# A change to a kernel

A Trainium2 kernel in Tile. Each change is traced through the code before it is run; then its result is given, and at the end why.

## The inputs

From the reference program:

~~~python
kernel_name = 'mk_xattn_ffn_d2_seqx_r2_a0cdf3'
~~~

The reference program's inputs, by name, type and shape:

~~~text
x: float32 [2, 2048, 512]
ctx_1024: float32 [2, 128, 512]
mask_BxS2_bf0: bool [2, 128]
mask_1x1xSxS2_bk0: bool [1, 1, 2048, 128]
L0_xattn_Wq: float32 [512, 1024]
L0_xattn_Wk: float32 [512, 1024]
L0_xattn_Wv: float32 [512, 1024]
L0_xattn_Wo: float32 [1024, 512]
L0_xattn_ln_g: float32 [512]
L0_xattn_ln_b: float32 [512]
L0_ffn_clip_x: float32 [1]
L0_ffn_clip_down: float32 [1]
L0_ffn_w_gate: float32 [1408, 512]
L0_ffn_w_up: float32 [1408, 512]
L0_ffn_w_down: float32 [512, 1408]
L1_xattn_Wq: float32 [512, 512]
L1_xattn_bq: float32 [512]
L1_xattn_Wk: float32 [512, 512]
L1_xattn_bk: float32 [512]
L1_xattn_Wv: float32 [512, 512]
L1_xattn_bv: float32 [512]
L1_xattn_Wo: float32 [512, 512]
L1_xattn_bo: float32 [512]
L1_ffn_Wg: float32 [512, 512]
L1_ffn_bg: float32 [512]
L1_ffn_We: float32 [8, 512, 512]
L1_ffn_be: float32 [8, 512]
~~~

## The kernel

This version passes the check below. Parts that the changes do not touch are left out, as marked.

~~~python
import math
from contextlib import ExitStack
import numpy as np
import concourse.bass as bass
import concourse.tile as tile
from concourse import bass_isa, mybir
from concourse._compat import with_exitstack
from concourse.masks import make_identity
F32 = mybir.dt.float32
BF16 = mybir.dt.bfloat16
I32 = mybir.dt.int32
U32 = mybir.dt.uint32
U8 = mybir.dt.uint8
I8 = mybir.dt.int8
AF = mybir.ActivationFunctionType
ALU = mybir.AluOpType
AX = mybir.AxisListType
PSUM = bass.MemoryType.PSUM
DRAM = bass.MemoryType.DRAM
P = 128
B, S, T, D = 2, 2048, 128, 512
ND = D // P
NT = B * S // P
TPB = S // P
H0, DH0 = 16, 64
E0 = H0 * DH0
NG = H0 // 4
GROK = 30.0
H1, DH1 = 16, 32
I = 1408
NI = I // P
NE = 8
EPS = 1e-5
DX = D + 4
NTA = 22
NJA = NTA - (NE - 1)
NJB = NT - NJA + NE - 1
RAISE = 4.0
NOWHERE = float(2**20)
QMAX = 127.0
MAGIC = 12582912.0
MASKED = 1e-9
B0 = 256
NB0 = B0 // P
BF = 512
NBF = BF // P
B1 = 256
NB1 = B1 // P
@with_exitstack
def two_layers(ctx: ExitStack, tc: tile.TileContext, a, out):
# ... lines 51 to 53 left out
    const = ctx.enter_context(tc.tile_pool(name="const", bufs=1))
    xres = ctx.enter_context(tc.tile_pool(name="xres", bufs=1))
    small = ctx.enter_context(tc.tile_pool(name="small", bufs=4))
    dram = ctx.enter_context(tc.tile_pool(name="dram", bufs=1, space=DRAM))
    def load(dst, src):
        nc.sync.dma_start(out=dst, in_=src)
    ident = const.tile([P, P], F32, name="ident")
    make_identity(nc, ident)
    minus_half = const.tile([P, 1], F32, name="minus_half")
    nc.vector.memset(minus_half, -0.5)
    raised = const.tile([P, 1], F32, name="raised")
    nc.vector.memset(raised, 0.0)
    nc.vector.memset(raised[:1, :], RAISE)
    xw = [xres.tile([P, DX], F32, name=f"x{n}") for n in range(NT)]
    xs = [x[:, :D] for x in xw]
    def variance(x):
        st = small.tile([P, nc.vector.BN_STATS_DIM], F32, name="st")
        nc.vector.bn_stats(out=st, in_=x)
        mv = small.tile([P, nc.vector.BN_AGGR_DIM], F32, name="mv")
        nc.vector.bn_aggr(out=mv, in_=st)
        return mv
    def rsqrt_eps(dst, var):
        ve = small.tile([P, 1], F32, name="ve")
        nc.vector.tensor_scalar(ve, var, EPS, None, ALU.add)
        nc.gpsimd.tensor_tensor(dst, ve, minus_half, ALU.pow)
    def center(dst, x, mean, scale):
        nc.vector.tensor_scalar(dst, x, mean, scale, ALU.subtract, ALU.mult)
    def norm(dst, x):
        mv = variance(x)
        r = small.tile([P, 1], F32, name="r")
        rsqrt_eps(r, mv[:, 1:2])
        center(dst, x, mv[:, 0:1], r)
    def transposed(psum, src, n=ND):
        pt = psum.tile([P, n, P], F32, name="pt", tag="m")
        for c in range(n):
            nc.tensor.transpose(pt[:, c, :], src[:, c * P : (c + 1) * P], ident)
        return pt
    ffd = ExitStack()
    ffdp = ffd.enter_context(tc.tile_pool(name="ffd", bufs=1, side="right"))
    wdT = ffdp.tile([P, NI, D], BF16, name="wdT")
    sd = ffdp.tile([P, ND], F32, name="sd")
    sdb = ffdp.tile([P, D], F32, name="sdb")
    hmax = ffdp.tile([P, NT // NBF * NI], F32, name="hmax")
    ffu = ExitStack()
    ffup = ffu.enter_context(tc.tile_pool(name="ffu", bufs=1, side="right"))
    wgT = ffup.tile([P, ND, I], BF16, name="wgT")
    wuT = ffup.tile([P, ND, I], BF16, name="wuT")
    sg = ffup.tile([P, NI], F32, name="sg")
    su = ffup.tile([P, NI], F32, name="su")
    identb = ffup.tile([P, P], BF16, name="identb")
    nc.vector.tensor_copy(identb, ident)
    ones = ffup.tile([P, P], F32, name="ones")
    nc.vector.memset(ones, 1.0)
    mean1 = ffup.tile([P, NT], F32, name="mean1")
    rstd1 = ffup.tile([P, NT], F32, name="rstd1")
    amax1 = ffup.tile([P, NT], F32, name="amax1")
    wqs = [pool.tile([P, 2, 2, D], F32, name=f"wq{i}") for i, pool in enumerate((ffdp, ffup))]
# ... lines 111 to 115 left out
    with ExitStack() as l0:
        w0 = l0.enter_context(tc.tile_pool(name="w0", bufs=1))
        psm = l0.enter_context(tc.tile_pool(name="psm", bufs=2, space=PSUM))
        psq = l0.enter_context(tc.tile_pool(name="psq", bufs=1, space=PSUM))
        pss = l0.enter_context(tc.tile_pool(name="pss", bufs=1, space=PSUM))
        kTe = w0.tile([P, NG, B * T], F32, name="kTe")
        kTo = w0.tile([P, NG, B * T], F32, name="kTo")
        vh = [w0.tile([P, H0, DH0], F32, name=f"vh{b}") for b in range(B)]
        lng = w0.tile([P, ND], F32, name="lng")
        lnb = w0.tile([P, ND], F32, name="lnb")
        pad = w0.tile([P, B], F32, name="pad")
        wo = w0.tile([P, E0 // P, D], F32, name="wo")
        wtmp = l0.enter_context(tc.tile_pool(name="wtmp", bufs=2))
        mid = l0.enter_context(tc.tile_pool(name="mid", bufs=2))
        order = [b * TPB + j * NB0 + t for j in range(TPB // NB0) for b in range(B) for t in range(NB0)]
        homes = order[-23:]
        cx = [xs[n] for n in homes[16:18]]
        kvT = [xs[n].rearrange("p (c t) -> p c t", c=2) for n in homes[18:20]]
        turns_k = [xs[n].rearrange("p (i b t) -> p i b t", i=2, b=B) for n in homes[20:22]]
        cosk, sink = (xs[homes[22]][:, i * T : (i + 1) * T] for i in range(2))
        padu = w0.tile([P, B], U8, name="padu")
        for b in range(B):
# ... lines 138 to 144 left out
        for name in ("L0_ffn_clip_x", "L0_ffn_clip_down"):
            clips[name] = w0.tile([P, 1], F32, name=f"clip_{name}")
            nc.scalar.dma_start(out=clips[name], in_=a[name].partition_broadcast(P))
        wk, wv = [], []
        for g in range(NG):
            wk.append([])
            for i in range(2):
                w = xs[homes[2 * g + i]]
                load(w, a["L0_xattn_Wk"][g, :, i * D : (i + 1) * D])
                wk[g].append(w.rearrange("p (c o f) -> p c o f", c=2, o=2))
        for n in order[:NB0]:
            load(xs[n], x_in[n])
        xnTs = {}
        def features_in(k):
            xnTs[k] = mid.tile([P, ND, B0], F32, name="xnT", bufs=3)
            load(xnTs[k], a["x_turned"][k // B, k % B])
        for c in range(ND):
            wv.append([])
            for f in range(E0 // D):
                w = xs[homes[8 + 2 * c + f]]
                load(w, a["L0_xattn_Wv"][c * P : (c + 1) * P, f * D : (f + 1) * D])
                wv[c].append(w)
        for i, w in enumerate(wqs):
            load(w, a["L0_xattn_Wq"][2 * i * P : 2 * (i + 1) * P].rearrange("(c p) o f -> p c o f", p=P))
        for n in order[NB0 : 2 * NB0]:
            load(xs[n], x_in[n])
        tabs = {}
        def tables_in(j):
            tabs[j] = []
            for name in ("rope_cos", "rope_sin"):
                tab = mid.tile([P, B0], F32, name=name)
                load(tab, a[name][:, j * B0 : (j + 1) * B0])
                tabs[j].append(tab)
        tables_in(0)
        load(wo, a["L0_xattn_Wo"].rearrange("(c p) f -> p c f", p=P))
        for n in order[2 * NB0 : -23]:
            load(xs[n], x_in[n])
        def context():
            mvs, rs = [], []
            for b in range(B):
                mvs.append(variance(cx[b]))
                rs.append(small.tile([P, 1], F32, name="r"))
# ... lines 187 to 189 left out
            for b in range(B):
                pt = transposed(psm, cx[b])
                for c in range(ND):
                    dst = kvT[c // 2][:, c % 2, b * T : (b + 1) * T]
                    if b == 0:
                        nc.scalar.activation(
                            dst, pt[:, c, :], AF.Identity, bias=lnb[:, c : c + 1], scale=lng[:, c : c + 1]
                        )
                    else:
                        nc.vector.tensor_scalar(
                            dst, pt[:, c, :], lng[:, c : c + 1], lnb[:, c : c + 1], ALU.mult, ALU.add
                        )
        def keys(g):
            pk = psm.tile([P, 2, B * T], F32, name="pk", tag="m")
# ... lines 204 to 209 left out
            for k, (par, tab) in enumerate(((0, cosk), (1, sink), (1, cosk), (0, sink))):
# ... lines 211 to 214 left out
                )
            nc.gpsimd.tensor_tensor(kTe[:, g, :].rearrange("p (b k) -> p b k", b=B), t[0], t[1], ALU.subtract)
            nc.gpsimd.tensor_tensor(kTo[:, g, :].rearrange("p (b k) -> p b k", b=B), t[2], t[3], ALU.add)
        def values(b, f):
            pv = psq.tile([P, D], F32, name="pv", tag="pw", bufs=NB0)
            for c in range(ND):
                nc.tensor.matmul(
                    pv, kvT[c // 2][:, c % 2, b * T : (b + 1) * T], wv[c][f], start=(c == 0), stop=(c == ND - 1)
                )
            h = D // DH0
            nc.scalar.copy(vh[b][:, f * h : (f + 1) * h, :], pv.rearrange("p (h e) -> p h e", e=DH0))
        def quantised(w, scale):
            cols = w.shape[1]
            am = small.tile([P, 1], F32, name="am")
            nc.vector.tensor_reduce(am, w, AX.X, ALU.max, apply_absolute_value=True)
            nc.vector.tensor_scalar(scale, am, 1.0 / QMAX, None, ALU.mult)
            inv = small.tile([P, 1], F32, name="inv")
            nc.vector.reciprocal(inv, scale)
            nc.vector.tensor_scalar(w, w, inv, MAGIC, ALU.mult, ALU.add)
            wb = wtmp.tile([P, cols], BF16, name=f"wb_{cols}", bufs=2 if cols == D else 1)
            nc.vector.tensor_scalar(wb, w, MAGIC, None, ALU.subtract)
            return wb
        def gate_up_in(name, i):
            w = wtmp.tile([P, D], F32, name="w_in", tag="w_in", bufs=1)
            load(w, a[name][i * P : (i + 1) * P, :])
            return w
        def gate_up(w, dst, scales, i):
            wb = quantised(w, scales[:, i : i + 1])
            def turn():
                nc.sync.dma_start(out=dst[:, :, i * P : (i + 1) * P], in_=wb, transpose=True)
            return turn
        def down_in(j):
            w = wtmp.tile([P, I], F32, name="w_down", tag="w_down", bufs=1)
            load(w, a["L0_ffn_w_down"][j * P : (j + 1) * P, :])
            return w
        def down(w, j):
            wb = quantised(w, sd[:, j : j + 1])
            def turn():
                nc.sync.dma_start(out=wdT[:, :, j * P : (j + 1) * P], in_=wb, transpose=True)
            return turn
        makes = [(gate_up_in, ("L0_ffn_w_gate", i), gate_up, (wgT, sg, i)) for i in range(NI)]
        makes += [(gate_up_in, ("L0_ffn_w_up", i), gate_up, (wuT, su, i)) for i in range(NI)]
# ... lines 257 to 261 left out
        stat_dram = dram.tile([len(blocks), NB0, 2, P], F32, name="stat_dram")
        sc = pss.tile([P, 4, 512], F32, name="sc")
        def normed(k):
            stats[k] = small.tile([P, NB0, 2], F32, name="stat")
            for t, n in enumerate(tiles[k]):
                mv = variance(xs[n])
                ve = small.tile([P, 1], F32, name="ve")
                nc.vector.tensor_scalar(ve, mv[:, 1:2], 1.0 + EPS, EPS * EPS, ALU.mult, ALU.add)
                nc.vector.tensor_copy(stats[k][:, t, 0:1], mv[:, 0:1])
                nc.gpsimd.tensor_tensor(stats[k][:, t, 1:2], ve, minus_half, ALU.pow)
            if k > 1:
                features_in(k)
                turned_in(k)
        def turned_in(k):
            nc.sync.dma_start(out=stat_dram[k].rearrange("t s p -> p (t s)"), in_=stats[k].rearrange("p t s -> p (t s)"))
            along[k] = mid.tile([P, NB0, 2, P], F32, name="along", bufs=1)
            load(along[k], stat_dram[k].partition_broadcast(P))
        def by_token(k, i, op, engine):
            x = xnTs[k].rearrange("p c (t q) -> p c t q", t=NB0)
            engine.tensor_tensor(x, x, along[k][:, :, i].unsqueeze(1).to_broadcast([P, ND, NB0, P]), op)
        def centered(k):
            by_token(k, 0, ALU.subtract, nc.gpsimd)
        def scaled(k):
            by_token(k, 1, ALU.mult, nc.vector)
        def first_blocks(k):
            xn = mid.tile([P, NB0, D], F32, name="xn", tag="xnT", bufs=3)
            for t, n in enumerate(tiles[k]):
                center(xn[:, t, :], xs[n], stats[k][:, t, 0:1], stats[k][:, t, 1:2])
            xnTs[k] = mid.tile([P, ND, B0], F32, name="xnT", bufs=3)
            def rest():
                for c0 in range(0, ND, 2):
                    pt = psm.tile([P, 2, B0], F32, name="pt", tag="m")
                    for c in range(2):
                        for t in range(NB0):
                            nc.tensor.transpose(
                                pt[:, c, t * P : (t + 1) * P], xn[:, t, (c0 + c) * P : (c0 + c + 1) * P], ident
                            )
                    affine(k, c0, pt)
            return rest
        def affine(k, c0, pt=None):
            for c in range(c0, c0 + 2):
                nc.scalar.activation(
                    xnTs[k][:, c, :], xnTs[k][:, c, :] if pt is None else pt[:, c - c0, :], AF.Identity, bias=lnb[:, c : c + 1], scale=lng[:, c : c + 1]
                )
        def queries(u, par):
            k, g = divmod(u, NG)
            j, b = blocks[k]
            if par == 0:
                if j not in tabs:
                    tables_in(j)
                ropes[u] = [mid.tile([P, B0], F32, name=f"rt{i}", bufs=1) for i in range(4)]
            pq, rt = psm.tile([P, B0], F32, name="pq", tag="m"), ropes[u]
            for c in range(ND):
                nc.tensor.matmul(
                    pq, wqs[c // 2][:, c % 2, par, g * P : (g + 1) * P], xnTs[k][:, c, :], start=(c == 0), stop=(c == ND - 1)
                )
            cos, sin = tabs[j]
            if par == 0:
                nc.vector.tensor_tensor(rt[0], pq, cos, ALU.mult)
                nc.vector.tensor_tensor(rt[1], pq, sin, ALU.mult)
                return
            qs[u] = [mid.tile([P, B0], F32, name=f"q{i}") for i in range(2)]
            nc.vector.tensor_tensor(rt[2], pq, sin, ALU.mult)
            nc.gpsimd.tensor_tensor(qs[u][0], rt[0], rt[2], ALU.subtract)
            nc.vector.tensor_tensor(rt[3], pq, cos, ALU.mult)
            nc.gpsimd.tensor_tensor(qs[u][1], rt[3], rt[1], ALU.add)
        def scores(u):
            k, g = divmod(u, NG)
# ... lines 330 to 337 left out
            prs[u] = pr = mid.tile([P, 4, B0], F32, name="pr")
            nc.scalar.activation(pr, sc[:, :, :B0], AF.Tanh, scale=1.0 / (math.sqrt(DH0) * GROK))
            nc.scalar.activation(pr, pr, AF.Exp, bias=pad[:, b : b + 1], scale=GROK)
            if j == 0:
                nc.gpsimd.affine_select(
# ... lines 343 to 345 left out
        def mixed(u):
            k, g = divmod(u, NG)
            b = blocks[k][1]
            atts[u] = mid.tile([P, 2, B0], F32, name="att")
            for at, lhs in enumerate((None, 0, 32)):
                for h in range(4):
                    nc.tensor.matmul(
                        sc[32 * h : 32 * h + 32, at, B0:],
                        ones[:, :32] if lhs is None else vh[b][:, 4 * g + h, lhs : lhs + 32],
                        prs[u][:, h, :], start=True, stop=True, tile_position=(0, 32 * h),
                    )
            rd = mid.tile([P, B0], F32, name="rd", bufs=1)
            nc.vector.reciprocal(rd, sc[:, 0, B0:])
            nc.vector.tensor_tensor(atts[u], sc[:, 1:3, B0:], rd.unsqueeze(1).to_broadcast([P, 2, B0]), ALU.mult)
        def projected(u, t):
            k, g = divmod(u, NG)
            if g == 0:
                pws[k, t] = psq.tile([P, D], F32, name="pw", tag="pw", bufs=NB0)
            pw = pws[k, t]
            for f in range(2):
                nc.tensor.matmul(
                    pw, atts[u][:, f, t * P : (t + 1) * P], wo[:, 2 * g + f, :],
                    start=(g == 0 and f == 0), stop=(g == NG - 1 and f == 1),
                )
        def finished(k, t):
            n = tiles[k][t]
            nc.vector.tensor_tensor(xs[n], xs[n], pws[k, t], ALU.add)
            mv = variance(xs[n])
            nc.vector.tensor_copy(mean1[:, n : n + 1], mv[:, 0:1])
            rsqrt_eps(rstd1[:, n : n + 1], mv[:, 1:2])
        def largest(k, t):
            n = tiles[k][t]
            xn = mid.tile([P, D], F32, name="xn1", bufs=1)
            center(xn, xs[n], mean1[:, n : n + 1], rstd1[:, n : n + 1])
            nc.vector.tensor_reduce(amax1[:, n : n + 1], xn, AX.X, ALU.max, apply_absolute_value=True)
        def steps_along(j):
            dg = wtmp.tile([P, P], F32, name="dg", bufs=1)
            nc.vector.tensor_scalar(dg, ident, sd[:, j : j + 1], None, ALU.mult)
            def rest():
                pd = psm.tile([P, P], F32, name="pdg", tag="m")
                nc.tensor.matmul(pd, ones, dg, start=True, stop=True)
                nc.scalar.copy(sdb[:, j * P : (j + 1) * P], pd)
            return rest
        turns, diags = {}, {}
        nblk = len(blocks)
        loaded = []
        E = mybir.EngineType
        with tc.manual_schedule(engines={E.PE, E.DVE, E.Activation, E.Pool}):
            context()
            for g in range(NG):
                keys(g)
                if g == 1:
                    normed(0)
                if g == 2:
                    turn = first_blocks(0)
# ... lines 401 to 405 left out
            values(1, 0)
            normed(1)
            queries(0, 1)
            values(1, 1)
            for n in homes:
                load(xs[n], x_in[n])
            queries(1, 0)
            queries(1, 1)
            for u in range(nu + 2):
# ... lines 415 to 423 left out
                if 0 < u <= nu:
                    mixed(u - 1)
                if u + 2 < nu:
                    queries(u + 2, 1)
# ... lines 428 to 460 left out
                if g == 0:
                    if 0 < k < nblk - 1:
                        scaled(k + 1)
                    if k + 2 < nblk:
                        normed(k + 2)
                if u == NG:
                    for name, clip in clips.items():
                        kept[name] = const.tile([P, 1], F32, name=f"kept_{name}")
# ... lines 469 to 475 left out
    sched = ctx.enter_context(ExitStack())
    sched.enter_context(tc.manual_schedule(engines={mybir.EngineType.PE}))
    x_dram = dram.tile([NT * P, DX], F32, name="x_dram")
    h_dram = dram.tile([NT, P, NI, P], F32, name="h_dram")
    l1 = ctx.enter_context(ExitStack())
    w1 = l1.enter_context(tc.tile_pool(name="w1", bufs=1, reuse_waits="tile"))
    at = l1.enter_context(ExitStack())
    wa = at.enter_context(tc.tile_pool(name="wa", bufs=1, reuse_waits="tile"))
    wq1 = wa.tile([P, ND, D], F32, name="wq1")
    wo1 = wa.tile([P, ND, D], F32, name="wo1")
    kT1 = wa.tile([P, ND, B * T], F32, name="kT1")
    v1 = [wa.tile([P, D], F32, name=f"v1_{b}") for b in range(B)]
    wgate = wa.tile([P, ND, D], F32, name="wgate")
    rowadd = w1.tile([P, D], F32, name="rowadd")
    bq = wa.tile([P, ND], F32, name="bq")
    bob = wa.tile([P, D], F32, name="bob")
    masks = wa.tile([P, TPB, T], U8, name="masks")
    ones1 = wa.tile([P, DH1], F32, name="ones1")
    def table(shape, pattern, base=0, channel=0, dtype=BF16):
        ti = w1.tile([P, *shape], I32, name="ti", tag="ti")
        nc.gpsimd.iota(ti, pattern=pattern, base=base, channel_multiplier=channel)
        t = w1.tile([P, *shape], dtype, name=f"t{len(tables)}")
        tables.append(t)
        nc.vector.tensor_copy(t, ti)
        return t
    tables = []
    iota_e = table([NE], [[1, NE]], dtype=F32)
# ... lines 503 to 506 left out
    before = w1.tile([P, P], BF16, name="before")
    nc.vector.memset(before, 1.0)
    nc.gpsimd.affine_select(
        out=before, in_=before, pattern=[[1, P]], compare_op=ALU.is_ge, fill=0.0, base=-1, channel_multiplier=-1
    )
    onesb = w1.tile([P, P], BF16, name="onesb")
    nc.vector.memset(onesb, 1.0)
    hot = w1.tile([P, NT, NE], BF16, name="hot")
    cum = w1.tile([P, NT + 1, NE], BF16, name="cum")
    nc.vector.memset(cum[:, 0, :], 0.0)
    def act_step(psum, name, column_maxima):
        m = small.tile([P, 1], F32, name="m")
        nc.vector.tensor_reduce(m, column_maxima, AX.X, ALU.max)
        mb = small.tile([P, P], F32, name="mb", bufs=1)
        nc.vector.tensor_copy(mb, m.to_broadcast([P, P]))
        pm = psum.tile([P, P], F32, name="pm", tag="m")
        nc.tensor.transpose(pm, mb, ident)
        gm = small.tile([P, 1], F32, name="gm")
        nc.vector.tensor_reduce(gm, pm, AX.X, ALU.max)
        step = const.tile([P, 1], F32, name=f"step_{name}")
        nc.vector.tensor_scalar(step, gm, kept[name], 1.0 / QMAX, ALU.mult, ALU.mult)
        inv = const.tile([P, 1], F32, name=f"inv_{name}")
        nc.vector.reciprocal(inv, step)
        return step, inv
    with ExitStack() as up:
        psm = up.enter_context(tc.tile_pool(name="psm_ff", bufs=2, space=PSUM))
        psg = up.enter_context(tc.tile_pool(name="psg_ff", bufs=3, space=PSUM))
        work = up.enter_context(tc.tile_pool(name="ffwork", bufs=3, reuse_waits="tile"))
        kv = up.enter_context(tc.tile_pool(name="kv1", bufs=1, reuse_waits="tile"))
        ctxT = kv.tile([P, ND, B * T], F32, name="ctxT")
        bk = kv.tile([P, ND], F32, name="bk")
        bvb = kv.tile([P, D], F32, name="bvb")
# ... lines 539 to 547 left out
        def keys(f):
            pk = psm.tile([P, B * T], F32, name="pk", tag="m")
            for c in range(ND):
                nc.tensor.matmul(
                    pk, wk1[:, c, f * P : (f + 1) * P], ctxT[:, c, :], start=(c == 0), stop=(c == ND - 1)
                )
            nc.scalar.activation(kT1[:, f, :], pk, AF.Identity, bias=bk[:, f : f + 1])
        def values(b):
            pv = psm.tile([P, D], F32, name="pv", tag="m")
            for c in range(ND):
                nc.tensor.matmul(
                    pv, ctxT[:, c, b * T : (b + 1) * T], wv1[:, c, :], start=(c == 0), stop=(c == ND - 1)
                )
            def rest():
                nc.scalar.copy(v1[b], pv)
                nc.gpsimd.tensor_tensor(v1[b], v1[b], bvb, ALU.add)
            return rest
        for f in range(2):
            keys(f)
        sx, isx = act_step(psm, "L0_ffn_clip_x", amax1)
        for f in range(2, ND):
            keys(f)
        rsx = kv.tile([P, NT], F32, name="rsx")
        nc.vector.tensor_scalar(rsx, rstd1, isx, None, ALU.mult)
        gsc = kv.tile([P, NI], F32, name="gsc")
        nc.vector.tensor_scalar(gsc, sg, sx, None, ALU.mult)
        usc = kv.tile([P, NI], F32, name="usc")
        nc.vector.tensor_scalar(usc, su, sx, None, ALU.mult)
        xqs, xqTs = {}, {}
        def quantised_x(n):
            xi = work.tile([P, D], I8, name="xi", bufs=2)
            center(xi, xs[n], mean1[:, n : n + 1], rsx[:, n : n + 1])
            xqs[n] = work.tile([P, D], BF16, name="xq", bufs=4)
            nc.vector.tensor_copy(xqs[n], xi)
        def turned_x(n):
            blk, t = divmod(n, NBF)
            if t == 0:
                xqTs[blk] = work.tile([P, ND, BF], BF16, name="xqT", bufs=2)
            if blk > 0:
                nc.sync.dma_start(out=xqTs[blk][:, :, t * P : (t + 1) * P], in_=xqs[n], transpose=True)
                return
            pt = psm.tile([P, ND, P], BF16, name="ptx", tag="m")
            for c in range(ND):
                nc.tensor.transpose(pt[:, c, :], xqs[n][:, c * P : (c + 1) * P], identb)
            nc.scalar.copy(xqTs[blk][:, :, t * P : (t + 1) * P], pt)
        for n in range(NBF):
            quantised_x(n)
# ... lines 595 to 599 left out
        vrow = kv.tile([nq, P], F32, name="vrow")
        load(vrow[: NE * ND, :], a["L1_ffn_be"].rearrange("e (q f) -> (e q) f", f=P))
        load(vrow[NE * ND :, :], a["L1_ffn_bg"].rearrange("(q f) -> q f", f=P))
        wrow = kv.tile([nq, ND, P], F32, name="wrow")
# ... lines 604 to 607 left out
        nc.vector.tensor_tensor(wrow[:, 0, :], wrow[:, 0, :], wrow[:, 1, :], ALU.add)
        nc.vector.tensor_scalar(vrow, vrow, 1.0 / (ND * RAISE), None, ALU.mult)
        nc.vector.scalar_tensor_tensor(vrow, wrow[:, 0, :], -1.0 / ND, vrow, ALU.mult, ALU.add)
        v_dram = dram.tile([NE + 1, D], F32, name="v_dram")
        nc.sync.dma_start(out=v_dram.rearrange("e (q f) -> (e q) f", f=P), in_=vrow)
        load(rowadd, v_dram[NE].partition_broadcast(P))
        for c in range(ND):
            nc.gpsimd.tensor_tensor(wgate[:, c, :], wgate[:, c, :], rowadd, ALU.add)
        for blk in range(NT // NBF):
            for i in range(NI):
                pg = psg.tile([P, BF], F32, name="pg")
                pu = psg.tile([P, BF], F32, name="pu")
                for w, dst in ((wgT, pg), (wuT, pu)):
                    for c in range(ND):
                        nc.tensor.matmul(
                            dst, w[:, c, i * P : (i + 1) * P], xqTs[blk][:, c, :],
                            start=(c == 0), stop=(c == ND - 1),
                        )
                gate = work.tile([P, BF], F32, name="gate")
                nc.scalar.activation(gate, pg, AF.Silu, scale=gsc[:, i : i + 1])
                h = work.tile([P, NBF, P], F32, name="h", bufs=4)
                hf = h.rearrange("p t q -> p (t q)")
                nc.vector.scalar_tensor_tensor(hf, pu, usc[:, i : i + 1], gate, ALU.mult, ALU.mult)
                col = blk * NI + i
                nc.vector.tensor_reduce(hmax[:, col : col + 1], hf, AX.X, ALU.max, apply_absolute_value=True)
                nc.sync.dma_start(
                    out=h_dram[blk * NBF : (blk + 1) * NBF, :, i, :].rearrange("t p q -> p t q"), in_=h
                )
                t, odd = divmod(i, 2)
                n = (blk + 1) * NBF + t
                if t < NBF and n < NT:
                    if odd == 0:
                        quantised_x(n)
                if i >= 3 and i % 2 == 1:
                    n = (blk + 1) * NBF + (i - 3) // 2
                    if n < NT:
                        turned_x(n)
            if blk == 1:
                load(h_first, h_dram[0])
        E = mybir.EngineType
        sched.close()
        sched.enter_context(tc.manual_schedule(engines={E.PE, E.DVE, E.Activation, E.Pool}))
        rest = values(0)
        sh, ish = act_step(psm, "L0_ffn_clip_down", hmax)
        rest()
        rest = values(1)
        nc.scalar.activation(hi_first, h_first, AF.Identity, scale=ish)
        nc.vector.tensor_scalar(sdb, sdb, sh, None, ALU.mult)
        rest()
    ffu.close()
    psm = l1.enter_context(tc.tile_pool(name="psm_l1", bufs=4, space=PSUM))
    pss = l1.enter_context(tc.tile_pool(name="pss_l1", bufs=1, space=PSUM))
    big = at.enter_context(tc.tile_pool(name="big1", bufs=1))
    mid = at.enter_context(tc.tile_pool(name="mid1", bufs=2))
    dwn = ExitStack()
    work = dwn.enter_context(tc.tile_pool(name="ffdown", bufs=2, side="right", reuse_waits="tile"))
    his, hbs = {0: hi_first}, {}
    def rounded(n):
        if 0 < n < NT:
            h = work.tile([P, NI, P], F32, name="hq", bufs=3)
            load(h, h_dram[n])
            his[n] = work.tile([P, NI, P], I8, name="hi")
            nc.scalar.activation(his[n], h, AF.Identity, scale=ish)
    def widened(n):
        if n < NT:
            hbs[n] = work.tile([P, NI, P], BF16, name="hb")
            nc.vector.tensor_copy(hbs[n], his[n])
    def down(n):
        py = psm.tile([P, D], F32, name="py", tag="m")
        for i in range(NI):
            nc.tensor.matmul(py, hbs[n][:, i, :], wdT[:, i, :], start=(i == 0), stop=(i == NI - 1))
        y = work.tile([P, D], F32, name="y")
        nc.vector.tensor_tensor(y, py, sdb, ALU.mult)
        nc.gpsimd.tensor_tensor(xs[n], xs[n], y, ALU.add)
    scs, xTs, qTs, keeps, ss_, sums, pTs_, os_ = {}, {}, {}, {}, {}, {}, {}, {}
    xn1s = {}
    def center_by(dst, x, mean, r):
        nc.vector.scalar_tensor_tensor(dst, x, mean, r.to_broadcast([P, D]), ALU.subtract, ALU.mult)
    def normed(n):
        mv = variance(xs[n])
        r = small.tile([P, 1], F32, name="r")
        rsqrt_eps(r, mv[:, 1:2])
        def rest():
            xn1s[n] = mid.tile([P, D], F32, name="xn1")
            center_by(xn1s[n], xs[n], mv[:, 0:1], r)
        return rest
    def turned1(n):
        blk, t = divmod(n, NB1)
        if t == 0:
            xTs[blk] = big.tile([P, ND, B1], F32, name="xT1")
        pt = transposed(psm, xn1s[n])
        nc.scalar.copy(xTs[blk][:, :, t * P : (t + 1) * P], pt)
    def queries(blk, fs):
        if blk not in qTs:
            qTs[blk] = mid.tile([P, ND, B1], F32, name="qT1")
        for f in fs:
            pq = psm.tile([P, B1], F32, name="pq", tag="m")
            for c in range(ND):
                nc.tensor.matmul(
                    pq, wq1[:, c, f * P : (f + 1) * P], xTs[blk][:, c, :], start=(c == 0), stop=(c == ND - 1)
                )
            nc.scalar.activation(
                qTs[blk][:, f, :], pq, AF.Identity, bias=bq[:, f : f + 1], scale=1.0 / math.sqrt(DH1)
            )
    def kept_keys(n):
        keeps[n] = mid.tile([P, T], F32, name="keep", bufs=1)
        nc.vector.tensor_scalar(keeps[n], masks[:, n % TPB, :], -1.0, 1.0, ALU.mult, ALU.add)
    def scores(n):
        b, qT, t = n // TPB, qTs[n // NB1], n % NB1
        sc = scs[n] = pss.tile([P, 4, 4, T], F32, name="sc1")
        for c in range(4):
            for r in range(4):
                rows = slice(32 * r, 32 * r + 32)
                nc.tensor.matmul(
                    sc[:, r, c, :], qT[rows, c, t * P : (t + 1) * P], kT1[rows, c, b * T : (b + 1) * T],
                    start=True, stop=True, tile_position=(32 * r, 0),
                )
        ss_[n] = []
        for half in range(2):
            s = big.tile([P, 8, T], F32, name=f"s1_{half}")
# ... lines 728 to 731 left out
            mx = small.tile([P, 8], F32, name="mx")
            nc.vector.tensor_reduce(mx, s, AX.X, ALU.max, negate=True)
            ss_[n].append((s, mx))
    def exponentials(n):
        sums[n] = small.tile([P, 16], F32, name="sums")
        for half, (s, mx) in enumerate(ss_[n]):
            for h in range(8):
                accum = {"accum_out": sums[n][:, 8 + h : 9 + h]} if half else {}
                nc.scalar.activation(s[:, h, :], s[:, h, :], AF.Exp, bias=mx[:, h : h + 1], **accum)
    def shares(n, half):
        s, sm = ss_[n][half][0], sums[n][:, 8 * half : 8 * half + 8]
        if half == 0:
            nc.vector.tensor_reduce(sm, s, AX.X, ALU.add)
        rs = small.tile([P, 8], F32, name="rs")
        nc.vector.reciprocal(rs, sm)
        nc.gpsimd.tensor_tensor(s, s, rs.unsqueeze(2).to_broadcast([P, 8, T]), ALU.mult)
    def turned(n):
        pTs_[n] = pTs = []
        for r in range(4):
            s = ss_[n][r // 2][0][:, 4 * (r % 2) : 4 * (r % 2) + 4, :]
            pt = transposed(psm, s.rearrange("p h k -> p (h k)"))
            nc.scalar.copy(s, pt)
            pTs.append(s)
    def mixed(n):
        b, pTs = n // TPB, pTs_[n]
        po = psm.tile([P, 4, P], F32, name="po1", tag="m")
        for c in range(4):
            for r in range(4):
                h = 4 * c + r
                nc.tensor.matmul(
                    po[32 * r : 32 * r + 32, c, :], v1[b][:, h * DH1 : (h + 1) * DH1], pTs[r][:, c, :],
                    start=True, stop=True, tile_position=(0, 32 * r),
                )
        os_[n] = mid.tile([P, 4, P], F32, name="oT", bufs=1)
        nc.scalar.copy(os_[n], po)
    def biased(n):
        nc.gpsimd.tensor_tensor(xs[n], xs[n], bob, ALU.add)
    def projected(n):
        pw = psm.tile([P, D], F32, name="pw1", tag="m")
        for c in range(ND):
            nc.tensor.matmul(pw, os_[n][:, c, :], wo1[:, c, :], start=(c == 0), stop=(c == ND - 1))
        nc.vector.tensor_tensor(xs[n], xs[n], pw, ALU.add)
    xn2, xn2T, pls, picks = {}, {}, {}, {}
    def normed2(n):
        mv = variance(xs[n])
        nc.vector.tensor_copy(xw[n][:, D : D + 1], mv[:, 0:1])
        r = xw[n][:, D + 1 : D + 2]
        rsqrt_eps(r, mv[:, 1:2])
        xn2[n] = mid.tile([P, D], F32, name="xn2", bufs=1)
        return lambda: center_by(xn2[n], xs[n], mv[:, 0:1], r)
    def turned2(n):
        pt = transposed(psm, xn2[n])
        xn2T[n] = mid.tile([P, ND, P], F32, name="xnT1", bufs=1)
        nc.scalar.activation(xn2T[n], pt, AF.Identity, bias=raised)
    def logits(n):
        pl = pls[n] = psm.tile([P, D], F32, name="pl", tag="m")
        for c in range(ND):
            nc.tensor.matmul(pl, xn2T[n][:, c, :], wgate[:, c, :], start=(c == 0), stop=(c == ND - 1))
        m8 = small.tile([P, 8], F32, name="m8")
        nc.vector.max(out=m8, in_=pl)
        negm = small.tile([P, 1], F32, name="negm")
        nc.vector.tensor_scalar(negm, m8[:, 0:1], -1.0, None, ALU.mult)
        i8 = small.tile([P, 8], U32, name="i8")
        nc.vector.max_index(out=i8, in_max=m8, in_values=pl)
        picks[n] = negm, i8
    def gated(n):
        negm, i8 = picks[n]
        pe = small.tile([P, 1], F32, name="pe1")
        nc.scalar.activation(
            scs[min(n + 2, NT - 1)][:, 0].rearrange("p c k -> p (c k)"), pls[n], AF.Exp, bias=negm, accum_out=pe
        )
        ei = small.tile([P, 1], U32, name="ei")
        nc.vector.tensor_scalar(ei, i8[:, 0:1], NE - 1, None, ALU.bitwise_and)
        ef = small.tile([P, 1], F32, name="ef")
        nc.vector.tensor_copy(ef, ei)
        nc.vector.tensor_scalar(hot[:, n, :], iota_e, ef, None, ALU.is_equal)
        nc.gpsimd.tensor_tensor(cum[:, n + 1, :], cum[:, n, :], hot[:, n, :], ALU.add)
        nc.vector.memset(xw[n][:, D + 3 : D + 4], 0.0)
        def rest():
            nc.vector.reciprocal(xw[n][:, D + 2 : D + 3], pe)
            nc.sync.dma_start(out=x_dram[n * P : (n + 1) * P, :], in_=xw[n])
        return rest
    def part(n, shape, dtype=F32, at=0):
        size = math.prod(shape)
        v = xw[n][:, at : at + (size * mybir.dt.size(dtype) + 3) // 4]
        if dtype is not F32:
            v = v.bitcast(dtype)[:, :size]
        if len(shape) == 1:
            return v
        names = "abc"[: len(shape)]
        return v.rearrange(f"p ({' '.join(names)}) -> p {' '.join(names)}", **dict(zip(names, shape)))
    def floor_div(dst, src, by, up=0):
        nc.vector.tensor_scalar(dst, src, 1.0 / by, (up - (by - 1) / 2.0) / by, ALU.mult, ALU.add)
        nc.vector.tensor_scalar(dst, dst, MAGIC, MAGIC, ALU.add, ALU.subtract)
    def along(k):
        return part(16, [NE], at=NE * k)
    lim, tile_of = along(0), {}
    def sums_up_to(src, k):
        rows = [along(k), along(k + 1)]
        cur, shift = None, 1
        while shift < NE:
            a_, b_ = (src if cur is None else rows[cur]), rows[0 if cur is None else 1 - cur]
            nc.vector.tensor_copy(b_[:, :shift], a_[:, :shift])
            nc.vector.tensor_tensor(b_[:, shift:], a_[:, shift:], a_[:, : NE - shift], ALU.add)
            cur, shift = (0 if cur is None else 1 - cur), 2 * shift
        return rows[cur]
    def routing(first):
        nt, nj = (NTA, NJA) if first else (NT, NJB)
        hotf = hot[:, :nt, :].rearrange("p n e -> p (n e)")
        prank = psm.tile([P, nt, NE], F32, name="prank", tag="m")
        prf = prank.rearrange("p n e -> p (n e)")
        nc.tensor.matmul(prf, before, hotf, start=True, stop=False)
        nc.tensor.matmul(prf, onesb, cum[:, :nt, :].rearrange("p n e -> p (n e)"), start=False, stop=True)
        pc = psm.tile([P, NE], F32, name="pcnt", tag="m")
        nc.tensor.matmul(pc, onesb, cum[:, nt, :], start=True, stop=True)
        rank = part(15, [nt, NE])
        nc.vector.tensor_copy(rank, prank)
        cnt, tl, base = along(1), along(2), along(3)
        nc.vector.tensor_copy(cnt, pc)
        yield
        if first:
            floor_div(tl, cnt, P)
            end = sums_up_to(tl, 4)
# ... lines 855 to 870 left out
        )
        k = 18 if first else 19
        tef = part(k, [nj])
        nc.vector.tensor_reduce(tef, le, AX.X, ALU.add)
# ... lines 875 to 878 left out
        limb = lim.unsqueeze(1).to_broadcast([P, nt, NE])
        nc.vector.tensor_tensor(slot, rank, limb, ALU.is_ge if first else ALU.is_lt)
        nc.vector.scalar_tensor_tensor(slot, slot, NOWHERE, rank, ALU.mult, ALU.add)
        nc.vector.tensor_tensor(slot, slot, base.unsqueeze(1).to_broadcast([P, nt, NE]), ALU.add)
# ... lines 883 to 911 left out
        pi = psm.tile([P, 2, nj], F32, name="pid", tag="m")
# ... lines 913 to 920 left out
        for j in range(nj):
            j_ = j if first else NJA + j
            tile_of[j_] = te[0:1, j : j + 1], tok[:, j : j + 1], row[:, j : j + 1]
    out_rows = out.rearrange("b t d -> (b t) d")
    NJ = NJA + NJB
    ring = {}
    def gathered(j):
        if j < NJ:
            nc.gpsimd.indirect_dma_start(
                out=xw[j % 6], out_offset=None, in_=x_dram[: (NTA if j < NJA else NT) * P, :],
                in_offset=bass.IndirectOffsetOnAxis(ap=tile_of[j][2], axis=0),
            )
    def centered_x(j):
        if j < NJ:
            x = xw[j % 6]
            center(part(6 + j % 3, [D]), x[:, :D], x[:, D : D + 1], x[:, D + 1 : D + 2])
    def turned_x2(j):
        if j < NJ:
            pt = transposed(psm, part(6 + j % 3, [D]))
            ring[j] = part(9 + j % 3, [ND, P])
            nc.scalar.activation(ring[j], pt, AF.Identity, bias=raised)
    def expert(j):
        te, tok, _ = tile_of[j]
# ... lines 944 to 946 left out
        pz = psm.tile([P, D], F32, name="pz", tag="m")
        for c in range(ND):
            nc.tensor.matmul(pz, ring[j][:, c, :], we[:, bass.ds(e, 1), c, :], start=(c == 0), stop=(c == ND - 1))
        centered_x(j + 2)
        x, acc = xw[j % 6], part(12 + j % 3, [D])
        nc.scalar.activation(acc, pz, AF.Relu, scale=x[:, D + 2 : D + 3])
        nc.vector.tensor_tensor(acc, acc, x[:, :D], ALU.add)
        nc.gpsimd.indirect_dma_start(
            out=out_rows, out_offset=bass.IndirectOffsetOnAxis(ap=tok, axis=0),
            in_=acc, in_offset=None, bounds_check=NT * P - 1, oob_is_err=False,
        )
    nblk = NT // NB1
    held = 4
    widened(0)
    rounded(1)
    rests = []
    for n in range(NT - held):
        rounded(n + 2)
        widened(n + 1)
        for rest in rests:
            rest()
        down(n)
        rests = []
        if n == NT - held - 6:
            rests = [normed(t) for t in range(NB1)]
        if n == NT - held - 5:
            for t in range(NB1):
                turned1(t)
        if n >= NT - held - 4:
            f = n - NT + held + 4
            queries(0, range(f, f + 1))
        if n == NT - held - 2:
            rests = [normed(NB1 + t) for t in range(NB1)]
        if n == NT - held - 1:
            for t in range(NB1):
                turned1(NB1 + t)
    kept_keys(0)
    widened(NT - held + 1)
    for n in range(NT - held + 2, NT):
        rounded(n)
    route = None
    for n in range(NT):
        blk, t = n // NB1, n % NB1
        ahead = blk + 1 < nblk
        fs = range(t * ND // NB1, (t + 1) * ND // NB1)
        if n > 0:
            biased(n - 1)
        rest1 = normed((blk + 2) * NB1 + t) if blk + 2 < nblk else None
        scores(n)
        if ahead:
            queries(blk + 1, fs[:1])
        exponentials(n)
        if n == 0:
            for i in range(NT - held, NT - held + 2):
                down(i)
                widened(i + 2)
# ... lines 1003 to 1008 left out
        if n > 0:
            projected(n - 1)
            normed2(n - 1)()
        rest = gated(n - 2) if n > 1 else None
        if n + 1 < NT:
            kept_keys(n + 1)
        if ahead:
            queries(blk + 1, fs[1:])
        if n == 0:
            for i in range(NT - held + 2, NT):
                down(i)
            dwn.close()
            ffd.close()
            moe = ctx.enter_context(tc.tile_pool(name="moe", bufs=1, side="right"))
            we = moe.tile([P, NE, ND, D], F32, name="we")
            for e in range(NE):
                load(we[:, e], a["L1_ffn_We"][e].rearrange("(c p) f -> p c f", p=P))
        if 4 <= n < 4 + 2 * NE:
            e, half = divmod(n - 4, 2)
            if half == 0:
                load(rowadd, v_dram[e].partition_broadcast(P))
            for c in range(2 * half, 2 * half + 2):
                nc.gpsimd.tensor_tensor(we[:, e, c, :], we[:, e, c, :], rowadd, ALU.add)
        if not ahead:
            expert(n - NT + NB1)
        turned(n)
        if rest:
            rest()
        if n > 0:
            turned2(n - 1)
        mixed(n)
        if t == NB1 - 1 and blk + 2 < nblk:
            for t in range(NB1):
                turned1((blk + 2) * NB1 + t)
        if n == NTA + 2:
            route = routing(True)
        if route:
            for _ in range(3 if n == NTA + 2 else 2):
                if next(route, route) is route:
                    route = None
                    for j in range(4):
                        gathered(j)
                    break
        if n == NT - NB1 - 1:
            for j in range(2):
                centered_x(j)
            turned_x2(0)
    biased(NT - 1)
    projected(NT - 1)
    normed2(NT - 1)()
    logits(NT - 2)
    gated(NT - 2)()
# ... lines 1061 to 1072 left out
def kernel(**inputs):
# ... lines 1074 to 1089 left out
    angle = np.arange(S, dtype=np.float32)[None, :] * np.tile(freq, 4)[:, None]
# ... lines 1091 to 1094 left out
    for name, v in arrays.items():
        v = np.ascontiguousarray(v)
        sent[f"in_{name}"] = v
        aps[name] = nc.dram_tensor(f"in_{name}", v.shape, mybir.dt.from_np(v.dtype), kind="ExternalInput").ap()
    out = nc.dram_tensor("out_x", (B, S, D), F32, kind="ExternalOutput").ap()
    with tile.TileContext(nc) as tc:
        two_layers(tc, aps, out)
    r = run_bass_kernel_spmd(nc, [sent], core_ids=[0])
    return r.results[0]["out_x"]
~~~

## The check

Each version is built for the chip and then run in the instruction-level simulator with its race detector on. The run must end, and the outputs must be finite and agree with the reference within bounds. A version can fail by a data race, a semaphore race, a deadlock, NaN or inf, wrong values, a read of memory that it has not written, or a refusal by the build. The simulator fills memory that was never written with NaN and refuses most reads of bytes that still belong to an earlier tile. Tile gives a tile its slot at its first write; tiles of one tag take their slots in the order in which the code first writes them, while other ready work may be reordered; a deadlock over slots is found when the kernel is built.

## Change 1, to the kernel above

~~~diff
--- before.py
+++ after.py
@@ -11,6 +11,7 @@
 I32 = mybir.dt.int32
 U32 = mybir.dt.uint32
 U8 = mybir.dt.uint8
+U16 = mybir.dt.uint16
 I8 = mybir.dt.int8
 AF = mybir.ActivationFunctionType
 ALU = mybir.AluOpType
@@ -683,6 +684,19 @@
     xn1s = {}
     def center_by(dst, x, mean, r):
         nc.vector.scalar_tensor_tensor(dst, x, mean, r.to_broadcast([P, D]), ALU.subtract, ALU.mult)
+    def split(x):
+        planes = mid.tile([P, 2 * D], U16, name="planes")
+        nc.gpsimd.tensor_copy(
+            planes.rearrange("p (h f) -> p h f", h=2), x.bitcast(U16).rearrange("p (f h) -> p h f", h=2)
+        )
+        nc.sync.dma_start(
+            out=x.bitcast(U16).rearrange("p (b q) -> p b q", q=P), in_=planes, transpose=True
+        )
+    def joined(dst, x):
+        nc.scalar.copy(
+            dst.bitcast(U16).rearrange("p c (q h) -> p h c q", h=2),
+            x.bitcast(U16).rearrange("p (h c q) -> p h c q", h=2, c=ND),
+        )
     def normed(n):
         mv = variance(xs[n])
         r = small.tile([P, 1], F32, name="r")
@@ -690,13 +704,13 @@
         def rest():
             xn1s[n] = mid.tile([P, D], F32, name="xn1")
             center_by(xn1s[n], xs[n], mv[:, 0:1], r)
+            split(xn1s[n])
         return rest
     def turned1(n):
         blk, t = divmod(n, NB1)
         if t == 0:
             xTs[blk] = big.tile([P, ND, B1], F32, name="xT1")
-        pt = transposed(psm, xn1s[n])
-        nc.scalar.copy(xTs[blk][:, :, t * P : (t + 1) * P], pt)
+        joined(xTs[blk][:, :, t * P : (t + 1) * P], xn1s[n])
     def queries(blk, fs):
         if blk not in qTs:
             qTs[blk] = mid.tile([P, ND, B1], F32, name="qT1")
@@ -778,11 +792,15 @@
         r = xw[n][:, D + 1 : D + 2]
         rsqrt_eps(r, mv[:, 1:2])
         xn2[n] = mid.tile([P, D], F32, name="xn2", bufs=1)
-        return lambda: center_by(xn2[n], xs[n], mv[:, 0:1], r)
+        def rest():
+            center_by(xn2[n], xs[n], mv[:, 0:1], r)
+            first = xn2[n].rearrange("p (c q) -> p c q", c=ND)[:, :, 0:1]
+            nc.gpsimd.tensor_scalar(first, first, RAISE, None, ALU.add)
+            split(xn2[n])
+        return rest
     def turned2(n):
-        pt = transposed(psm, xn2[n])
         xn2T[n] = mid.tile([P, ND, P], F32, name="xnT1", bufs=1)
-        nc.scalar.activation(xn2T[n], pt, AF.Identity, bias=raised)
+        joined(xn2T[n], xn2[n])
     def logits(n):
         pl = pls[n] = psm.tile([P, D], F32, name="pl", tag="m")
         for c in range(ND):
@@ -967,16 +985,15 @@
             rest()
         down(n)
         rests = []
-        if n == NT - held - 6:
+        if n == NT - held - 9:
             rests = [normed(t) for t in range(NB1)]
         if n == NT - held - 5:
             for t in range(NB1):
                 turned1(t)
+            rests = [normed(NB1 + t) for t in range(NB1)]
         if n >= NT - held - 4:
             f = n - NT + held + 4
             queries(0, range(f, f + 1))
-        if n == NT - held - 2:
-            rests = [normed(NB1 + t) for t in range(NB1)]
         if n == NT - held - 1:
             for t in range(NB1):
                 turned1(NB1 + t)
@@ -1034,9 +1051,9 @@
         turned(n)
         if rest:
             rest()
+        mixed(n)
         if n > 0:
             turned2(n - 1)
-        mixed(n)
         if t == NB1 - 1 and blk + 2 < nblk:
             for t in range(NB1):
                 turned1((blk + 2) * NB1 + t)
~~~

### Trace

1. The hunks in order.
   - `U16` is added as a dtype name.
   - `split` adds tag `planes` in `mid` (`bufs=2`, [128, 1024] u16), a Pool copy, and a transposing DMA on `nc.sync` that writes back over its argument. `joined` adds a ScalarE copy that interleaves halves.
   - `normed`'s `rest` calls `split(xn1s[n])`. `turned1` loses its PE transposes and its PSUM tile of tag `m`.
   - `normed2`'s `rest` adds RAISE to four columns of `xn2` on Pool, then splits. `turned2` uses `joined`.
   - The down loop starts `normed(0)` and `normed(1)` at `NT - held - 9`, and `normed(2)` and `normed(3)` at `NT - held - 5`.
   - `mixed(n)` moves ahead of `turned2(n - 1)`.

2. Do the indices give a true transpose? `x.bitcast(U16).rearrange("p (f h) -> p h f", h=2)` puts half h of feature f at planes[q, 512h + f]. The transposing DMA has the form of `dst[:, :, i * P : (i + 1) * P]` from `wb`: out[p, b, q] = in[q, 128b + p]. With b = 4h + c, the result at u16 column (4h + c)·128 + q of partition p is half h of x[q, 128c + p]. `joined` reads it as `(h c q)` and writes dst[p, c, 2q + h]. For q = 3, c = 2, p = 5, feature 261 of token 3 goes to dst[5, 2, 3] with both halves in their own places. Both operands of the copy have shape [128, 2, 4, 128]. The index algebra is right.

3. Do the copies keep the bits? Pool and ScalarE are given U16 on both sides, so each half is an integer of at most 65535. ScalarE computes in fp32 by the Trainium skill's page on it, and 65535 is below 2^24, so an identity copy returns the same integer. All are SBUF operands, so the narrow-write rule of PSUM does not apply. Element starts are multiples of 2 bytes. Values are preserved.

4. Is the transposing DMA legal? The Trainium skill's DMA page asks for issue from SP or ACT, an SBUF destination, a 2-byte dtype and a partition count that is a multiple of 16. Here it is `nc.sync`, `xn1` or `xn2`, U16, and 128. That page names bf16 and fp16 beside "2-byte"; whether the builder takes uint16 is not printed, though the movement depends on size. Source and destination are different tiles, so no bytes are read and overwritten within the transfer. All the kernel's printed transposes are on `nc.sync`, hence one stream.

5. Does RAISE land where it did? `raised` was 4.0 on partition 0 and 0 elsewhere, so it added 4 to xn2T[0, c, :], that is, to features 0, 128, 256 and 384 of every token. `xn2[n].rearrange("p (c q) -> p c q", c=ND)[:, :, 0:1]` names those four columns in token layout. The Pool add follows `center_by` and precedes the Pool copy. These two Pool accesses stay on the same partitions, and the tile dependency orders them. Same sums.

6. The down loop by hand: NT = 32 and held = 4, so n runs 0 to 27.
   - n = 19: the variance of xs[0] and xs[1] is taken, after `down(0)` and `down(1)` long since.
   - n = 20: both are centred and split into the two `xn1` slots and two `planes` slots.
   - n = 23: `turned1(0)` and `turned1(1)` read them into xTs[0]; then the variances of xs[2] and xs[3] are taken.
   - n = 24: the rests write the next two `xn1` tiles, after those reads in program order. `queries(0, ...)` handles f = 0 here, up to f = 3 at n = 27.
   - n = 27: `turned1(2)` and `turned1(3)` first write xTs[1], after `queries(0, range(3, 4))`.

   `xT1` has one slot in `big`, and its readers precede the next writer. The deferred `mv` and `r` tiles have four slots, and only two are used per pair.

7. Main loop: could a slot wait close a cycle? At middle trip n = 10, `normed2(9)()` runs DVE centre, Pool add, Pool copy, SP transpose; then `mixed(10)`, then ScalarE's `joined` in `turned2(9)`. The next `xn2` is first written in trip 11, after that read. The Pool copy waits at most for the transpose two `planes` tiles earlier, whose only input is an earlier Pool copy. SP loads such as `rowadd` wait for earlier Pool adds, and SP is not in the `manual_schedule` set, so it may take ready work. The call of `rest1` is not printed; its tile count per block is two, matched by two `turned1` calls. No cycle appears.

8. Does the reorder break PSUM or a single slot? `mixed(n)` uses `pTs_[n]`, filled by `turned(n)` before it, and `oT`, whose reader `projected(n - 1)` came earlier in the trip. `turned2` no longer takes a tag `m` tile, so pressure on the four slots falls. xn2T[n - 1] follows `logits(n - 2)` if that lies in the omitted lines before `gated(n - 2)`; the printed tail has that order. In the reordered span the PSUM reads that go away were ScalarE's of `pt`, with the tile itself.

9. Are cross-engine accesses ordered after the bitcasts? The same tile objects are named throughout: DVE write, Pool read, DMA write, ScalarE read. Tile tracks each and emits the semaphores, including the write-after-read of `xn1` by the DMA against Pool. No wait is written by hand.

10. Space when `moe` is open, in bytes per partition with 32-byte padding.
    - const 768; xres 32 × 2080 = 66560; small about 2944.
    - w1, printed part, 3680.
    - wa 8192·3 + 4096·2 + 32 + 2048·2 + 128 = 37024.
    - big 12288.
    - mid 4096 + 8192 + 512 + 2048·3 + planes 4096 = 23040.
    - moe 65536.

    The sum is 211840, against 212992 for 208 KiB usable on the Trainium skill's SBUF page. That leaves 1152 bytes for the omitted tables of `w1` (lines 503 to 506) and any other omitted tile. One table of 128 entries with its I32 `ti` would take about 750 and fit; larger ones would not. The deciding lines are left out, so this stays open. In the earlier phase, with `ffd` and `ffdown` instead of `moe`, the sum is 211840 − 65536 + 21888 + 29440 = 197632, which leaves about 15 KB.

11. Weighing. No printed line gives a race, a wrong index, or a read of unwritten bytes. The riskiest new access is the transposing DMA written over `xn1` or `xn2`; it is closed by the separate source `planes`, the (h c q) match in `joined`, and the tile dependencies. The remaining risk is a build refusal: SBUF space next to `moe` first, then U16 in the transpose or the bitcast of a sliced tile. A pass is the likelier forecast, with refusal second.

Verdict before the run: it passes the check (chance of passing: 68 in 100).

### Result

The version passed the check.

## Why change 1 passed

A near version produced NaN or inf:

~~~text
NonfiniteError: planes_7217 has 253 nan elements, 0.193023681640625%
~~~

From that version to this one:

~~~diff
--- before.py
+++ after.py
@@ -691,5 +691,5 @@
         )
         nc.sync.dma_start(
-            out=x.bitcast(BF16).rearrange("p (b q) -> p b q", q=P), in_=planes.bitcast(BF16), transpose=True
+            out=x.bitcast(U16).rearrange("p (b q) -> p b q", q=P), in_=planes, transpose=True
         )
     def joined(dst, x):
~~~

The place most easily broken is the transpose that must move raw 16-bit halves of fp32 numbers. `planes` holds low halves (h = 0, the lower address) in columns 0 to 511 and high halves in 512 to 1023. A low half is arbitrary mantissa bits: read as bf16, 254 of its 65536 patterns are NaN (exponent all ones, fraction nonzero).

The near version gave the DMA `planes.bitcast(BF16)`, and the simulator stopped at `planes_7217 has 253 nan elements`. The tile has 128 × 1024 = 131072 elements, and 253 of them is the message's 0.193 %. Its 65536 low halves, if spread evenly, would give 254. So those were likely just such halves, not bad arithmetic.

The passing line, `out=x.bitcast(U16).rearrange("p (b q) -> p b q", q=P), in_=planes, transpose=True`, differs only in the dtype of its two operands, and a U16 pattern cannot be NaN. The Pool copy and `joined` also use U16 on both sides, and integers up to 65535 are exact in fp32.

The deciding rule, that an operand is tested for NaN under the dtype it is read as, is inferred from the message and the diff together; the message itself names only the tile and the count. On a chip (not run) the BF16 form would likely move the same bytes.

The trace in hindsight. Step 2's index match and step 3's exact integers carry the pass for the compute copies. Step 4 treats the DMA's dtype as a legality matter alone; no step asks what a 16-bit half looks like under a float dtype, the risk the near version met.

The result settles step 4's doubt that the builder takes uint16, and step 10's: the omitted tiles fit beside the printed 211840 bytes. Steps 7, 8 and 10 rested partly on left-out lines (the `rest1` call, `logits(n - 2)`, the tables) and said so.

To carry over. When a change moves fp32 data as 16-bit halves, check the dtype of every operand that carries the halves, the DMA's included: under a float dtype arbitrary low bits can read as NaN in the simulator, under U16 they cannot.
